# A change to a kernel

A Trainium2 kernel in raw Bass. Each change is traced through the code before it is run; then its result is given, and at the end why.

## The inputs

From the reference program:

~~~python
kernel_name = 'mk_flamingo_gated_d2_seqx_r8_8a2b3d'
~~~

The reference program's inputs, by name, type and shape:

~~~text
x: float32 [16, 64, 256]
ctx_1024: float32 [16, 64, 128]
mask_BxS2_bf1: bool [16, 64]
g_xattn: float32 [2]
g_ffn: float32 [2]
L0_xattn_Wq: float32 [256, 256]
L0_xattn_bq: float32 [256]
L0_xattn_Wk: float32 [128, 256]
L0_xattn_bk: float32 [256]
L0_xattn_Wv: float32 [128, 256]
L0_xattn_bv: float32 [256]
L0_xattn_Wkv_dca: float32 [128, 512]
L0_xattn_bkv_dca: float32 [512]
L0_xattn_qn_w: float32 [16]
L0_xattn_qn_b: float32 [16]
L0_xattn_kn_w: float32 [16]
L0_xattn_kn_b: float32 [16]
L0_xattn_kn_dca_w: float32 [16]
L0_xattn_kn_dca_b: float32 [16]
L0_xattn_Wo: float32 [256, 256]
L0_xattn_bo: float32 [256]
L0_ffn_gate_w: float32 [16, 256]
L0_ffn_Wg: float32 [16, 256, 64]
L0_ffn_Wu: float32 [16, 256, 64]
L0_ffn_Wd: float32 [16, 64, 256]
L0_ffn_sWg: float32 [256, 64]
L0_ffn_sWu: float32 [256, 64]
L0_ffn_sWd: float32 [64, 256]
L0_ffn_shared_gate_w: float32 [256, 1]
L1_xattn_Wq: float32 [256, 2048]
L1_xattn_Wk: float32 [128, 1024]
L1_xattn_Wv: float32 [128, 1024]
L1_xattn_Wo: float32 [2048, 256]
L1_ffn_lut: float32 [16]
L1_ffn_gate_idx: int32 [688, 256]
L1_ffn_up_idx: int32 [688, 256]
L1_ffn_down_idx: int32 [256, 688]
~~~

## The kernel

This version passes the check below. Parts that the changes do not touch are left out, as marked.

~~~python
from contextlib import ExitStack
import numpy as np
import concourse.bass as bass
from concourse import mybir
ALU = mybir.AluOpType
ACT = mybir.ActivationFunctionType
F32 = mybir.dt.float32
F32R = mybir.dt.float32r
BF16 = mybir.dt.bfloat16
I32 = mybir.dt.int32
U32 = mybir.dt.uint32
U8 = mybir.dt.uint8
AX = mybir.AxisListType.X
P = 128
B, S, D = 16, 64, 256
DV = 128
GROUPS = 4
TG = B * S // GROUPS
BG = TG // S
TILES = TG // P
DC = D // P
# ... lines 22 to 26 left out
E, F, TOPK = 16, 64, 4
EC = E * F // P
NL = E + 2
H1, HD1, KV1 = 16, 128, 8
HALF = H1 // 2
PAIRS1 = HALF // 2
HG = H1 // GROUPS
# ... lines 34 to 48 left out
GCW = HG * D + HG // 2 * 2 * DV + HG * D
# ... lines 50 to 58 left out
    def up(self):
        self.n += 1
        return self.sem, 1
    def at(self, g, n):
        return self.sem, g * self.per_group + (n + self.base)
    def last(self, g):
        return self.sem, self.n + self.base
def build(nc, a):
    ctx = ExitStack()
    with ctx:
# ... lines 69 to 74 left out
        ps = ctx.enter_context(nc.psum_tensor("ps", [P, 8, 512], F32))[:]
# ... lines 76 to 79 left out
        ident, parity = const[:, 0:P], const[:, P:P + 2]
# ... lines 81 to 96 left out
        xT_hi = sb("xT_hi", [P, DC, TG], F32R)
        xT_lo = sb("xT_lo", [P, DC, TG], F32R)
# ... lines 99 to 131 left out
        wq_hi, wkv_hi, wkvd_hi, wo_hi = wA(wA_hi)
        wq_lo, wkv_lo, wkvd_lo, wo_lo = wA(wA_lo)
# ... lines 134 to 138 left out
        eg_hi, eu_hi, ed_hi = wB(wB_hi)
        eg_lo, eu_lo, ed_lo = wB(wB_lo)
# ... lines 141 to 144 left out
        sgu_hi, sd_hi, wr_hi = wS(wS_hi)
        sgu_lo, sd_lo, wr_lo = wS(wS_lo)
# ... lines 147 to 153 left out
        const_in, gates_in, x0_in, x_in, ctxT_in, vec_in, lut_in, mask_in = (
            sem(n) for n in ("const_in", "gates_in", "x0_in", "x_in", "ctxT_in", "vec_in", "lut_in", "mask_in"))
        wA1_in, wA2_in, wS_in, sel_in, setup_pool, setup_act, setup_dve, out_done = (
            sem(n) for n in ("wA1_in", "wA2_in", "wS_in", "sel_in", "setup_pool", "setup_act", "setup_dve", "out_done"))
        ident_ready, mask_cleared = sem("ident_ready"), sem("mask_cleared")
        front = signals("front", stat=4, var_ready=1, rstd_ready=1, xn_ready=2, xT_done=1, hi_ready=1, lo_ready=1)
        A = signals("A", dve=5, act=1, ctx_hi=2, ctx_lo=2, kv_done=2, q_done=1, v_ready=2, offset_ready=TILES,
# ... lines 161 to 163 left out
                    o_done=1, x_done=1, prep_hi=1, prep_lo=2)
# ... lines 165 to 169 left out
        padded, sel_ready, vec2_in = sem("padded"), sem("sel_ready"), sem("vec2_in")
        wv_hi_ready, wv_lo_ready = sem("wv_hi_ready"), sem("wv_lo_ready")
        CH = EC + 1
        Bp = signals("B", dve=12, logits_done=1, shifted=1, exp_ready=1, gate_ready=1, comb_ready=2,
                     combT_done=1, combT_hi=1, combT_lo=1, gu_done=CH, tanh_ready=CH, h1=CH, h2=CH, bc_done=CH,
                     h3=CH, h_hi=CH, h_lo=CH, out_done=1, x_done=TILES, join_done=4, join_hi=4, join_lo=4)
        B_prep_in = sem("B_prep_in")
# ... lines 177 to 181 left out
        Dp = signals("D", gu_done=FC, tanh_ready=FC, h1=FC, h3=FC, h_hi=FC, h_lo=FC, out_done=1,
                     x_done=TILES)
        free_at_start = [s.start_at(n) for s, n in ((A["x_done"], 1), (Bp["x_done"], 1), (C["x_done"], 1),
                                                    (Dp["x_done"], 1), (Bp["join_lo"], 1), (Bp["h2"], 3), (Dp["h3"], 3))]
        def front_stats(dve, f, g):
            for t in range(TILES):
                nc.vector.bn_stats(stats[:, t, :], x[:, g * TILES + t, :]).then_inc(*front["stat"].up())
            for t in range(TILES):
                dve.wait_ge(*front["stat"].at(f, t + 1))
                dve.sem_inc(waited, 1)
                nc.vector.bn_aggr(mv[:, t, :], stats[:, t, :]).then_inc(*front["stat"].up())
            dve.wait_ge(*front["stat"].at(f, 4))
            nc.vector.tensor_scalar(ve, mv[:, :, 1], 1e-5, None, ALU.add).then_inc(*front["var_ready"].up())
        def front_norm(dve, f, g):
            dve.wait_ge(*front["rstd_ready"].at(f, 1))
            for t in range(TILES):
                nc.vector.tensor_scalar(xn[:, t, :], x[:, g * TILES + t, :], mv[:, t, 0:1], rstd[:, t:t + 1],
                                        ALU.subtract, ALU.mult).then_inc(*front["xn_ready"].up())
# ... lines 200 to 202 left out
        def front_pool(pool, f):
            pool.wait_ge(*front["var_ready"].at(f, 1))
            nc.gpsimd.tensor_tensor(rstd, ve, expo, ALU.pow).then_inc(*front["rstd_ready"].up())
# ... lines 206 to 224 left out
        def front_pe(pe, f, to):
            pe.wait_ge(*front["xn_ready"].at(f, TILES))
            turn(xn, to).then_inc(*front["xT_done"].up())
        def front_upper(act, f, to, hi=xT_hi):
            act.wait_ge(*front["xT_done"].at(f, 1))
            nc.scalar.copy(split_tokens(hi), ps[:, to, :]).then_inc(*front["hi_ready"].up())
        def front_lower(dve, f, to, hi=xT_hi, lo=xT_lo):
            dve.wait_ge(*front["hi_ready"].at(f, 1))
            nc.vector.tensor_tensor(split_tokens(lo), ps[:, to, :], split_tokens(hi).bitcast(F32),
                                    ALU.subtract).then_inc(*front["lo_ready"].up())
# ... lines 235 to 237 left out
        def after(g):
            return (g + 1) % GROUPS
        def mm3(out, l_hi, l_lo, r_hi, r_lo, start, stop, loose=False):
            for i, (l, r) in enumerate(((l_hi, r_hi), (l_hi, r_lo), (l_lo, r_hi))):
                last = nc.tensor.matmul(out, l, r, start=start and i == 0, stop=stop and i == 2)
            return last
# ... lines 244 to 252 left out
        b_q, b_out = slice(0, D), slice(3 * D, 4 * D)
# ... lines 254 to 263 left out
        aT_hi, aT_lo = (take_r(DC * TG).rearrange("p (c n) -> p c n", c=DC) for _ in range(2))
# ... lines 265 to 267 left out
        FRONT_A, KV, Q_BANK, QT, KT, VALUES, OUT_A = 3, 4, 6, 6, 4, 5, 7
# ... lines 269 to 286 left out
        def rows_by_weights(to, l_hi, l_lo, r_hi, r_lo):
            for t in range(TILES):
                for c in range(DC):
                    tok = slice(t * P, (t + 1) * P)
                    for i, (l, r) in enumerate(((l_hi, r_hi), (l_hi, r_lo), (l_lo, r_hi))):
                        nc.tensor.matmul(ps[:, to, t * D:(t + 1) * D], l[:, c, tok], r[:, c, :],
                                         start=t == 0 and c == 0 and i == 0, stop=False, skip_group_check=True)
        def rows_bias(to, cols_of):
            return nc.tensor.matmul(ps[:, to, :].rearrange("p (t n) -> p t n", t=TILES), bias_sel,
                                    bc_mid(bias_r[:, cols_of], TILES), start=False, stop=True,
                                    skip_group_check=True)
# ... lines 298 to 323 left out
        def pe_A_shift(pe, g, t):
            pe.wait_ge(*A["maxed"].at(g, 2 * t + 2))
            for c in range(2):
                o = ps[:, 2 * t + c, :].rearrange("p (k n) -> p k n", n=S)
                for i, (lo, hi) in enumerate(PARTS):
                    first = 16 * i + 8 * c
                    last = nc.tensor.matmul(o[:, :, lo:hi], ident_A, bc_last(neg_maxA[:, t, first:first + 8], hi - lo),
                                            start=False, stop=True, skip_group_check=True)
            last.then_inc(*A["shifted"].up())
# ... lines 333 to 352 left out
        def act_A_qk(act, n):
            act.wait_ge(*A["qT_done"].at(n, 1))
            for h in range(2):
                nc.scalar.activation(qx[:, :, h, :], ps[:, QT, :].rearrange("p (k n) -> p k n", n=S), ACT.Identity,
                                     scale=q_scale[:, h:h + 1], bias=q_shift[:, h:h + 1]
# ... lines 358 to 372 left out
        def dve_A_scale(dve, n):
# ... lines 374 to 383 left out
            for k, v in enumerate((ps[:, Q_BANK, :].rearrange("p (t n) -> p t n", t=TILES), ps[:, KV:KV + 2, 0:D])):
                if k:
                    dve.wait_ge(*A["v_ready"].at(n, 2))
                nc.vector.tensor_tensor(qk4[:, :, k, :].rearrange("p t (h n) -> p t h n", n=HD0),
                                        v.rearrange("p t (h n) -> p t h n", n=HD0),
                                        r[:, :, k, :].unsqueeze(3).broadcast_to([P, TILES, H0, HD0]),
                                        ALU.mult).then_inc(*A["scaled"].up())
        def dve_A_k(dve, n):
            dve.wait_ge(*A["qT_done"].at(n, 2))
            for i, (lo, hi) in enumerate(PARTS):
                nc.vector.tensor_scalar(kT[:, :, lo:hi], ps[:, KT, :].rearrange("p (k n) -> p k n", n=S)[:, :, lo:hi],
                                        cols[:, 2 + 2 * i:3 + 2 * i], cols[:, 3 + 2 * i:4 + 2 * i],
                                        ALU.mult, ALU.add).then_inc(*A["kT_ready"].up())
        def pe_A_probs(pe, g, t):
            pe.wait_ge(*A["probs_ready"].at(g, 2 * t + 2))
            for k in range(8):
                last = nc.tensor.transpose(ps[:, 2 * t + k // 4, k % 4 * P:(k % 4 + 1) * P],
                                           probs[:, t, 2 * k:2 * k + 2, :].rearrange("p a b -> p (a b)"), ident)
            last.then_inc(*A["pT_done"].up())
        def pe_A_values(pe, g):
            pe.wait_ge(*A["pT_ready"].at(g, TILES))
            pe.wait_ge(*A["v_ready"].at(g, 2))
            pe.wait_ge(*A["x_done"].at(g, 0))
            for i in range(DC * TILES):
                for h in range(2):
# ... lines 409 to 415 stand in the diff
            last.then_inc(*A["pv_done"].up())
# ... lines 417 to 424 stand in the diff
                                 scale=HD0 ** -0.5).then_inc(*A["exp_ready"].up())
        def act_A_probs(act, g, t):
# ... lines 427 to 439 stand in the diff
        def dve_A_top(dve, g, t):
            dve.wait_ge(*A["scores_done"].at(g, 1))
            s = split_tokens(ps[:, 2 * t:2 * t + 2, :]).rearrange("p (k n) -> p k n", n=S)
            for i, (lo, hi) in enumerate(PARTS):
                nc.vector.tensor_reduce(neg_maxA[:, t, 16 * i:16 * i + 16], s[:, :, lo:hi], AX,
                                        ALU.max, negate=True).then_inc(*A["maxed"].up())
        def dve_A_sum(dve, g, t):
            dve.wait_ge(*A["exp_ready"].at(g, t + 1))
            for i, (lo, hi) in enumerate(PARTS):
                nc.vector.tensor_reduce(smA[:, t, 16 * i:16 * i + 16], probs[:, t, :, lo:hi], AX,
                                        ALU.add).then_inc(*A["summed"].up())
            dve.wait_ge(*A["summed"].at(g, 2 * t + 2))
# ... lines 452 to 463 stand in the diff
            pool.wait_ge(*A["recip_ready"].at(g, t + 1))
            for i, (lo, hi) in enumerate(PARTS):
                v = probs[:, t, :, lo:hi]
                nc.gpsimd.tensor_tensor(v, v, bc_last(rcA[:, t, 16 * i:16 * i + 16], hi - lo),
                                        ALU.mult).then_inc(*A["probs_ready"].up())
        def pool_A_prep(pool, g, half):
            pool.wait_ge(*A["prep_hi"].at(g, 1))
            r = slice(half * GB // 2, (half + 1) * GB // 2)
            nc.gpsimd.tensor_tensor(wB_lo[:, bass.ds(g * GB, GB)][:, r], stage[:, r],
                                    wB_hi[:, bass.ds(g * GB, GB)][:, r].bitcast(F32), ALU.subtract
                                    ).then_inc(*A["prep_lo"].up())
        def keep_warm(n, bank):
            for _ in range(n):
                nc.tensor.matmul(ps[:, bank, :], shared_r[:, 0:P], shared_r[:, 0:512], start=True, stop=True)
        def pe_A_start(pe):
            pe.wait_ge(wA_hi_ready, 1)
            keep_warm(5, 0)
# ... lines 481 to 499 left out
        def pe_A(pe, g, more):
# ... lines 501 to 508 left out
            if more:
# ... lines 510 to 515 left out
                front_pe(pe, g + 2, FRONT_A)
            else:
                keep_warm(12, 4)
            pe_A_probs(pe, g, 0)
            if g:
                pe_A_out(pe, g - 1)
            if more:
                pe.wait_ge(*front["lo_ready"].at(g + 2, 1))
            pe_A_probs(pe, g, 1)
            if more:
                pe_A_turn(pe, n)
            else:
                keep_warm(4, 4)
# ... lines 529 to 538 stand in the diff
                nc.scalar.copy(bias_sel[r].rearrange("p (b n) -> p b n", b=2), bc_mid(ident[r, r], 2)
                               ).then_inc(ident_A_ready, 1)
            front_upper(act, 0, FRONT_A)
            nc.scalar.copy(ident_A, ident).then_inc(ident_A_ready, 1)
            act.wait_ge(centred, 6)
            nc.scalar.copy(bias_r[:, 0:3 * D], bias[:, 0:3 * D]).then_inc(bias_hi_ready, 1)
            act.wait_ge(wA2_in, 16)
            nc.scalar.copy(wA_hi[:, NWC + 2 * D:], stage[:, NWC + 2 * D:NWA]).then_inc(wA_hi_ready, 1)
            act.wait_ge(vec2_in, 16)
            nc.scalar.copy(bias_r[:, b_out], bias[:, b_out]).then_inc(bias_hi_ready, 1)
# ... lines 549 to 554 left out
            nc.scalar.copy(wS_hi, wS_in_raw).then_inc(setup_act, 1)
# ... lines 556 to 560 left out
        def act_A(act, g, more):
            n = g + 1
            act_A_exp(act, g, 0)
            act_A_exp(act, g, 1)
            if more:
                front_norm_act(act, g + 2, (g + 2) % GROUPS)
                act_A_square_q(act, n)
                act_A_square_k(act, n)
                front_upper(act, g + 2, FRONT_A)
            if more:
                act_A_guess(act, n)
            act_A_probs(act, g, 0)
            if more:
                act_A_v(act, n)
            act_A_probs(act, g, 1)
            if more:
                act_A_qk(act, n)
            if n + 1 < GROUPS:
                act_A_ctx(act, n + 1)
            act_A_upper(act, g)
            if more:
                act_A_prep(act, n)
# ... lines 583 to 634 left out
        def dve_A(dve, g, more):
# ... lines 636 to 642 left out
            if more:
                dve_A_var(dve, n, (0, 1))
                front_lower(dve, g + 2, FRONT_A)
                dve_A_scale(dve, n)
            if g:
                dve_A_add(dve, g - 1)
            if more:
                dve_A_k(dve, n)
            if n + 1 < GROUPS:
                if g:
                    dve.wait_ge(*A["x_done"].at(g, 0))
                front_stats(dve, g + 3, (g + 3) % GROUPS)
                dve_A_ctx(dve, n + 1)
            if n + 1 == GROUPS:
                dve.wait_ge(setup_act, 1)
                nc.vector.tensor_tensor(wS_lo, wS_in_raw, wS_hi.bitcast(F32), ALU.subtract).then_inc(setup_dve, 1)
                dve.wait_ge(mask_in, 32)
                nc.vector.tensor_copy(mask_n, mask_n8).then_inc(setup_dve, 1)
# ... lines 661 to 669 stand in the diff
            pool.wait_ge(*A["scaled"].at(0, 2))
            for i, r in enumerate((0, LOWER)):
                nc.gpsimd.tensor_copy(sel[r:r + E + 1].rearrange("p k n -> p (k n)"), sel_raw).then_inc(sel_ready, 1)
                pool.wait_ge(sel_ready, i + 1)
# ... lines 674 to 681 left out
        def sp_A(sp, g):
            sp.dma_start(stage[:, 0:GB], a["wB"][bass.ds(g, 1)].rearrange("o p n -> p (o n)")).then_inc(A_prep_in, 16)
            sp.wait_ge(A_prep_in, g * 16 + 16)
            sp.sem_inc(waited, 1)
            sp.wait_ge(*A["prep_lo"].at(g, 2))
            sp.sem_inc(waited, 1)
        take = carver(work)
        lgs = take(TILES * NL).rearrange("p (t n) -> p t n", t=TILES)
        m8, ixf = (take(TILES * 8).rearrange("p (t n) -> p t n", t=TILES) for _ in range(2))
        ix = take(TILES * 8).bitcast(U32).rearrange("p (t n) -> p t n", t=TILES)
        ex, chosen, wsel = (take(TILES * E).rearrange("p (t n) -> p t n", t=TILES) for _ in range(3))
        comb = take(TILES * (E + 1)).rearrange("p (t n) -> p t n", t=TILES)
        eq = take(TILES * E * TOPK).rearrange("p (t n k) -> p t n k", t=TILES, k=TOPK)
        wsum, wrec, whalf, sgate = (take(TILES) for _ in range(4))
        th, h1, h2, h3 = ([take(TG) for _ in range(3)] for _ in range(4))
        take_r = carver(workr)
        h_hi, h_lo = ([take_r(TG) for _ in range(3)] for _ in range(2))
# ... lines 699 to 706 stand in the diff
        wo1 = stage[:, HG * D + HG * DV:GCW].rearrange("p (h n) -> p h n", h=HG)
        JOIN = ((wM_hi, wM_lo), (wM_hi, wM_lo), (wN_hi, wN_lo), (wN_hi, wN_lo))
        def rows_B(k):
            return P if k < EC else F
        def gate_of(k):
# ... lines 712 to 859 stand in the diff
                nc.vector.max(m8[:, t, :], lgs[:, t, 0:E]).then_inc(*Bp["dve"].up())
            dve.wait_ge(*Bp["dve"].last(g))
            nc.vector.tensor_tensor(ex, lgs[:, :, 0:E], m8[:, :, 0:1].broadcast_to([P, TILES, E]),
                                    ALU.subtract).then_inc(*Bp["shifted"].up())
            for t in range(TILES):
                nc.vector.max_index(ix[:, t, :], m8[:, t, :], lgs[:, t, 0:E]).then_inc(*Bp["dve"].up())
            dve.wait_ge(*Bp["dve"].last(g))
            nc.vector.tensor_copy(ixf, ix).then_inc(*Bp["dve"].up())
            dve.wait_ge(*Bp["dve"].last(g))
            nc.vector.tensor_tensor(eq, iota.unsqueeze(1).unsqueeze(3).broadcast_to([P, TILES, E, TOPK]),
                                    ixf[:, :, 0:TOPK].unsqueeze(2).broadcast_to([P, TILES, E, TOPK]),
# ... lines 871 to 876 stand in the diff
            dve.wait_ge(*Bp["dve"].last(g))
            nc.vector.tensor_reduce(wsum, wsel, AX, ALU.add).then_inc(*Bp["dve"].up())
            dve.wait_ge(*Bp["dve"].last(g))
            nc.vector.reciprocal(wrec, wsum).then_inc(*Bp["dve"].up())
            dve.wait_ge(*Bp["dve"].last(g))
            nc.vector.tensor_scalar(whalf, wrec, 0.5, None, ALU.mult).then_inc(*Bp["dve"].up())
            dve.wait_ge(*Bp["dve"].last(g))
# ... lines 884 to 913 stand in the diff
                n = rows_B(k)
                pool.wait_ge(*Bp["h_hi"].at(g, k + 1))
                nc.gpsimd.tensor_tensor(h_lo[k % 3][0:n], h3[k % 3][0:n], h_hi[k % 3][0:n].bitcast(F32),
                                        ALU.subtract).then_inc(*Bp["h_lo"].up())
        def sp_B(sp, g):
            sp.dma_start(stage, a["wC"][bass.ds(g, 1)].rearrange("o p n -> p (o n)")).then_inc(B_prep_in, 16)
            sp.wait_ge(B_prep_in, g * 16 + 16)
            sp.sem_inc(waited, 1)
            sp.wait_ge(*Bp["join_done"].at(g, 4))
            sp.sem_inc(waited, 1)
        take = carver(work)
        qt = take(PAIRS1 * 2 * TG).rearrange("p (j b h n) -> p j b h n", j=PAIRS1, b=BG, h=2)
# ... lines 926 to 964 left out
        def pe_C(pe, g, more):
# ... lines 966 to 1026 left out
            every, first, second = range(HALF), range(HALF // 2), range(HALF // 2, HALF)
# ... lines 1028 to 1073 left out
        def act_C(act, g, more):
            def exps(u, s):
# ... lines 1076 to 1078 left out
                nc.scalar.activation(split_tokens(pC[:, s]), ps[:, 3 + s, :], ACT.Exp,
                                     scale=HD1 ** -0.5).then_inc(*C["exp_ready"].up())
# ... lines 1081 to 1163 left out
        def dve_C(dve, g, more):
# ... lines 1165 to 1175 left out
            def lower_probs(u):
                for s in range(2):
                    dve.wait_ge(*C["pT_hi"].at(g, 2 * u + s + 1))
                    lo, hi = (v.rearrange("p t (j n) -> p t j n", j=PAIRS1)[:, :, 2 * s:2 * s + 2, :]
# ... lines 1180 to 1188 left out
            def add(u):
# ... lines 1190 to 1192 left out
                xg = x[:, bass.ds(g * TILES, TILES), :]
# ... lines 1194 to 1258 left out
        def pool_C(pool, g):
            def scale(u):
# ... lines 1261 to 1317 left out
        def pe_D_gate_up(pe, g, k):
            hi, lo = xT_D(g)
# ... lines 1320 to 1353 left out
        def act_D_tanh(act, g, k):
            n = rows_D(k)
            act.wait_ge(*Dp["gu_done"].at(g, k + 1))
            nc.scalar.activation(fth[k % 3][0:n], gate_of(k)[0:n], ACT.Tanh,
                                 scale=0.5).then_inc(*Dp["tanh_ready"].up())
# ... lines 1359 to 1417 left out
        def _(sp):
# ... lines 1419 to 1440 left out
            sp.dma_start(sel_raw, a["sel"]).then_inc(sel_in, 16)
# ... lines 1442 to 1445 left out
            sp.wait_ge(setup_dve, 6)
# ... lines 1447 to 1452 left out
            for g in range(GROUPS):
                sp_D(sp, g)
            sp.wait_ge(out_done, 16 * GROUPS)
        @block.tensor
# ... lines 1457 to 1471 stand in the diff
            pe_C_start(pe)
            for g in range(GROUPS - 1):
                pe_C(pe, g, True)
            pe_C(pe, GROUPS - 1, False)
# ... lines 1476 to 1478 left out
        def _(act):
            act.wait_ge(centred, 3)
            nc.scalar.copy(wA_hi[:, 0:NWC], stage[:, 0:NWC]).then_inc(wA_hi_ready, 1)
# ... lines 1482 to 1485 left out
            r = slice(NWC, NWC + 2 * D)
            nc.scalar.copy(wA_hi[:, r], stage[:, r]).then_inc(wv_hi_ready, 1)
            act.wait_ge(const_in, 16)
            act.wait_ge(gates_in, 16)
# ... lines 1490 to 1499 stand in the diff
            nc.scalar.copy(ident_r, ident).then_inc(ident_ready, 1)
            act_C_start(act)
            for g in range(GROUPS - 1):
                act_C(act, g, True)
            act_C(act, GROUPS - 1, False)
            for g in range(GROUPS):
                act_D(act, g, g + 1 < GROUPS)
        @block.vector
        def _(dve):
            for signal, n in free_at_start:
# ... lines 1510 to 1522 stand in the diff
                nc.vector.memset(w, 0.0).then_inc(setup_dve, 1)
            dve.wait_ge(mask_cleared, 1)
            front_stats(dve, 9, 1)
# ... lines 1526 to 1532 left out
        def _(pool):
            nc.gpsimd.memset(expo, -0.5).then_inc(setup_pool, 1)
            nc.gpsimd.memset(workAr[:, 0:4 * TG].bitcast(F32), 0.0).then_inc(setup_pool, 1)
            for v in v2:
                nc.gpsimd.memset(v.rearrange("p t k h n -> p (t k h n)"), 0.0).then_inc(setup_pool, 1)
            pool.wait_ge(setup_pool, 4)
# ... lines 1539 to 1545 stand in the diff
            pool.wait_ge(*Bp["x_done"].at(GROUPS, 0))
            for g in range(GROUPS - 1):
                pool_C(pool, g)
# ... lines 1549 to 1554 left out
def laid_out(i):
    f = {}
    f["x"] = i["x"].reshape(GROUPS * TILES, P, D)
    c = i["ctx_1024"].reshape(B * S, DV)
    f["ctx_T"] = c.T
    f["ctx_n"] = c.reshape(GROUPS * TILES, P, DV)
# ... lines 1561 to 1588 left out
    up = [i[n].T.reshape(DC, P, GROUPS, IG).transpose(2, 1, 0, 3).reshape(GROUPS, P, -1)
          for n in ("L1_ffn_gate_idx", "L1_ffn_up_idx")]
# ... lines 1591 to 1603 left out
    sel = np.zeros((E + 1, EC + 1, P), np.float32)
# ... lines 1605 to 1621 left out
~~~

## The check

Each version is built for the chip and then run in the instruction-level simulator with its race detector on. The run must end, and the outputs must be finite and agree with the reference within bounds. A version can fail by a data race, a semaphore race, a deadlock, NaN or inf, wrong values, a read of memory that it has not written, or a refusal by the build. The simulator fills memory that was never written with NaN and refuses most reads of bytes that still belong to an earlier tile. The race detector takes semaphore waits and drains, with what follows from them, as order. Queue order serves between TensorE's matmuls and transposes, except in the row-tile case below; on another engine it does not order a compute instruction's write after an earlier compute instruction's read, whatever the distance. It also counts as data races, when nothing orders them, two engines on one PSUM bank and 32-partition quadrant, reads included; two matmuls from different row tiles of one tiling mode into one bank and quadrant; and two Pool instructions in which different Q7 cores both read or both write the same 16 partitions, the cores being counted from each operand's start partition. A wait on an engine's compute instruction covers its earlier compute instructions. Most reads of SBUF or PSUM bytes last written under another tensor's name are refused, padding included.

## Change 1, to the kernel above

~~~diff
--- before.py
+++ after.py
@@ -409,7 +409,7 @@
                     for p in range(PAIRS0):
                         for b in range(2):
                             r = slice(S * b, S * b + S)
-                            last = nc.tensor.matmul(ps[32 * p:32 * p + 32, VALUES + 2 * b, i * S:(i + 1) * S],
+                            last = nc.tensor.matmul(ps[32 * p:32 * p + 32, values_bank(g, b), i * S:(i + 1) * S],
                                                     v2[g % 2][r, i % TILES, i // TILES * PAIRS0 + p, h],
                                                     pT[r, p // 2, p % 2 * 4 + i, h * S:(h + 1) * S],
                                                     start=i == 0 and h == 0, stop=h == 1, skip_group_check=True)
@@ -417,8 +417,8 @@
         def pe_A_out(pe, g):
             pe.wait_ge(*A["an_hi"].at(g, 1))
             pe.wait_ge(*A["an_lo"].at(g, 1))
-            rows_by_weights(OUT_A, aT_hi, aT_lo, wo_hi, wo_lo)
-            rows_bias(OUT_A, b_out).then_inc(*A["o_done"].up())
+            rows_by_weights(out_bank(g), aT_hi, aT_lo, wo_hi, wo_lo)
+            rows_bias(out_bank(g), b_out).then_inc(*A["o_done"].up())
         def act_A_exp(act, g, t):
             act.wait_ge(*A["shifted"].at(g, t + 1))
             nc.scalar.activation(split_tokens(probs[:, t]), split_tokens(ps[:, 2 * t:2 * t + 2, :]), ACT.Exp,
@@ -427,13 +427,18 @@
             act.wait_ge(*A["pT_done"].at(g, t + 1))
             nc.scalar.copy(split_tokens(pT[:, t]), split_tokens(ps[:, 2 * t:2 * t + 2, :])
                            ).then_inc(*A["pT_ready"].up())
-        def attended():
-            return ps[:, VALUES:VALUES + 3:2, 0:DC * P].rearrange("p b (i n) -> p b i n", n=S)
+        def values_bank(g, b):
+            return VALUES + 2 * b if g + 1 < GROUPS else 2 + b
+        def out_bank(g):
+            return OUT_A if g + 1 < GROUPS else 3
+        def attended(g):
+            first, last = values_bank(g, 0), values_bank(g, 1)
+            return ps[:, first:last + 1:last - first, 0:DC * P].rearrange("p b (i n) -> p b i n", n=S)
         def by_batch(v):
             return split_tokens(v).rearrange("p (i b n) -> p b i n", b=2, n=S)
         def act_A_upper(act, g):
             act.wait_ge(*A["pv_done"].at(g, 1))
-            nc.scalar.copy(by_batch(aT_hi), attended()).then_inc(*A["an_hi"].up())
+            nc.scalar.copy(by_batch(aT_hi), attended(g)).then_inc(*A["an_hi"].up())
         def act_A_prep(act, g):
             act.wait_ge(A_prep_in, g * 16 + 16)
             nc.scalar.copy(wB_hi[:, bass.ds(g * GB, GB)], stage[:, 0:GB]).then_inc(*A["prep_hi"].up())
@@ -452,12 +457,12 @@
             nc.vector.reciprocal(rcA[:, t, :], smA[:, t, :]).then_inc(*A["recip_ready"].up())
         def dve_A_lower(dve, g):
             dve.wait_ge(*A["an_hi"].at(g, 1))
-            nc.vector.tensor_tensor(by_batch(aT_lo), attended(), by_batch(aT_hi).bitcast(F32),
+            nc.vector.tensor_tensor(by_batch(aT_lo), attended(g), by_batch(aT_hi).bitcast(F32),
                                     ALU.subtract).then_inc(*A["an_lo"].up())
         def dve_A_add(dve, g):
             dve.wait_ge(*A["o_done"].at(g, 1))
             xg = x[:, g * TILES:(g + 1) * TILES, :]
-            nc.vector.scalar_tensor_tensor(out=xg, in0=ps[:, OUT_A, :].rearrange("p (t n) -> p t n", t=TILES),
+            nc.vector.scalar_tensor_tensor(out=xg, in0=ps[:, out_bank(g), :].rearrange("p (t n) -> p t n", t=TILES),
                                            scalar=tg[:, 0:1], in1=xg, op0=ALU.mult,
                                            op1=ALU.add).then_inc(*A["x_done"].up())
         def pool_A_scale(pool, g, t):
@@ -529,10 +534,6 @@
             pe_A_values(pe, g)
             if more:
                 pe_A_scores(pe, n)
-        def pe_A_end(pe):
-            keep_warm(8, 0)
-            pe_A_out(pe, GROUPS - 1)
-            keep_warm(9, 0)
         def act_A_start(act):
             for half in range(2):
                 r = slice(half * S, half * S + S)
@@ -661,9 +662,9 @@
                 nc.vector.memset(ones_row, 1.0).then_inc(setup_dve, 1)
                 nc.vector.memset(mask_rows, 0.0).then_inc(mask_cleared, 1)
         def pool_A_start(pool):
-            front_pool(pool, 0)
             nc.gpsimd.memset(comb_rows.bitcast(F32), 0.0).then_inc(padded, 1)
             nc.gpsimd.memset(sel.rearrange("p k n -> p (k n)").bitcast(F32), 0.0).then_inc(padded, 1)
+            front_pool(pool, 0)
             front_pool_offset(pool, 1)
             pool.wait_ge(sel_in, 16)
             pool.wait_ge(padded, 2)
@@ -699,8 +700,6 @@
         comb_rows = take_r(TG)
         combT_hi, combT_lo = comb_rows[0:E + 1], comb_rows[LOWER:LOWER + E + 1]
         sel = take_r((EC + 1) * P).rearrange("p (k n) -> p k n", k=EC + 1)
-        logits = ps[:, 2, 0:TILES * NL]
-        combT = ps[0:E + 1, 6, TG:2 * TG]
         wqT, wkT = stage[:, 0:HG * D].rearrange("p (h n) -> p h n", h=HG), \
             stage[:, HG * D:HG * D + HG // 2 * DV].rearrange("p (h n) -> p h n", h=HG // 2)
         wvT = stage[:, HG * D + HG // 2 * DV:HG * D + HG * DV].rearrange("p (h n) -> p h n", h=HG // 2)
@@ -712,148 +711,244 @@
             return ps[:, (3, 4, 1)[k % 3], 0:TG]
         def up_of(k):
             return ps[:, (3, 4, 1)[k % 3], TG:2 * TG]
-        def up_B(k):
-            return up_of(k) if k < EC else gate_of(k)[F:2 * F]
         def spread_of(k):
             return ps[:, (5, 2)[k % 2], 0:TG]
-        def pe_B(pe, g):
+        def gate_B(g, k):
+            bank = (6, 5, 4, 1, 0, 3, 1, 4, 3)[k] if g == 0 else (3, 4, 1)[k % 3]
+            return ps[:, bank, 0:TG]
+        def up_B(g, k):
+            bank = (6, 5, 4, 1, 0, 3, 1, 4, 3)[k] if g == 0 else (3, 4, 1)[k % 3]
+            return ps[:, bank, TG:2 * TG] if k < EC else ps[F:2 * F, bank, 0:TG]
+        def logits_B(g):
+            return ps[:, 2 if g else 4, 0:TILES * NL]
+        def combT_B(g):
+            return ps[0:E + 1, 6, TG:2 * TG]
+        def pe_B_logits(pe, g):
             x_split(pe, 4 + g)
             for t in range(TILES):
                 for c in range(DC):
-                    last = mm3(logits[:, t * NL:(t + 1) * NL], xT_hi[:, c, t * P:(t + 1) * P],
+                    last = mm3(logits_B(g)[:, t * NL:(t + 1) * NL], xT_hi[:, c, t * P:(t + 1) * P],
                                xT_lo[:, c, t * P:(t + 1) * P], wr_hi[:, c, :], wr_lo[:, c, :], c == 0, c == DC - 1)
             last.then_inc(*Bp["logits_done"].up())
-            def gate_up(k):
-                pe.wait_ge(*Bp["h2"].at(g, k - 2))
-                if k < EC:
-                    col = slice(k % 2 * P, k % 2 * P + P)
-                    for o, w_hi, w_lo in ((gate_of(k), eg_hi, eg_lo), (up_of(k), eu_hi, eu_lo)):
-                        for c in range(DC):
-                            last = mm3(o, w_hi[:, k // 2, c, col],
-                                       w_lo[:, k // 2, c, col], xT_hi[:, c, :], xT_lo[:, c, :], c == 0, c == DC - 1)
-                else:
+        def pe_B_gate_up(pe, g, k):
+            pe.wait_ge(*Bp["h2"].at(g, k - 2))
+            if k < EC:
+                col = slice(k % 2 * P, k % 2 * P + P)
+                for o, w_hi, w_lo in ((gate_B(g, k), eg_hi, eg_lo), (up_B(g, k), eu_hi, eu_lo)):
                     for c in range(DC):
-                        last = mm3(gate_of(k), sgu_hi[:, c, :], sgu_lo[:, c, :], xT_hi[:, c, :],
-                                   xT_lo[:, c, :], c == 0, c == DC - 1)
-                last.then_inc(*Bp["gu_done"].up())
-            def spread(k):
-                if k >= 2:
-                    pe.wait_ge(*Bp["h3"].at(g, k - 1))
-                o = spread_of(k)
-                nc.tensor.matmul(o, sel[:, k, :], comb_rows, start=True, stop=True).then_inc(*Bp["bc_done"].up())
-            def down(k):
-                pe.wait_ge(*Bp["h_hi"].at(g, k + 1))
-                pe.wait_ge(*Bp["h_lo"].at(g, k + 1))
-                d_hi, d_lo = (ed_hi[:, k // 2, k % 2, :], ed_lo[:, k // 2, k % 2, :]) if k < EC else (sd_hi, sd_lo)
-                for t in range(TILES):
-                    last = mm3(ps[:, 6 + t, 0:D], h_hi[k % 3][:, t * P:(t + 1) * P],
-                               h_lo[k % 3][:, t * P:(t + 1) * P], d_hi, d_lo, k == 0, k == EC)
-                return last
-            def join(r):
-                if r == 0:
-                    pe.wait_ge(B_prep_in, g * 16 + 16)
-                pe.wait_ge(*Bp["join_lo"].at(g, r))
-                for i in range(2):
-                    h = 2 * (r % 2) + i
-                    for c in range(DC) if r < 2 else ():
-                        last = nc.tensor.matmul(ps[:, 0, i * D + c * DV:i * D + (c + 1) * DV],
-                                                wqT[:, h, c * P:(c + 1) * P], wkT[:, h // 2, :], start=True, stop=True)
-                    if r >= 2:
-                        last = nc.tensor.matmul(ps[:, 0, i * D:(i + 1) * D], wvT[:, h // 2, :],
-                                                wo1[:, h, :], start=True, stop=True)
-                last.then_inc(*Bp["join_done"].up())
-            gate_up(0)
-            gate_up(1)
-            join(0)
-            gate_up(2)
+                        last = mm3(o, w_hi[:, k // 2, c, col],
+                                   w_lo[:, k // 2, c, col], xT_hi[:, c, :], xT_lo[:, c, :], c == 0, c == DC - 1)
+            else:
+                for c in range(DC):
+                    last = mm3(gate_B(g, k), sgu_hi[:, c, :], sgu_lo[:, c, :], xT_hi[:, c, :],
+                               xT_lo[:, c, :], c == 0, c == DC - 1)
+            last.then_inc(*Bp["gu_done"].up())
+        def pe_B_comb(pe, g):
             pe.wait_ge(*Bp["x_done"].at(g, 0))
             pe.wait_ge(*Bp["comb_ready"].at(g, 2))
             for t in range(TILES):
-                last = nc.tensor.transpose(combT[:, t * P:(t + 1) * P], comb[:, t, :], ident)
+                last = nc.tensor.transpose(combT_B(g)[:, t * P:(t + 1) * P], comb[:, t, :], ident)
             last.then_inc(*Bp["combT_done"].up())
-            gate_up(3)
-            pe.wait_ge(*Bp["combT_hi"].at(g, 1))
-            pe.wait_ge(*Bp["combT_lo"].at(g, 1))
-            spread(0)
-            spread(1)
-            join(1)
-            gate_up(4)
-            down(0)
-            spread(2)
-            down(1)
-            spread(3)
+        def pe_B_spread(pe, g, k):
+            if k == 0:
+                pe.wait_ge(*Bp["combT_hi"].at(g, 1))
+                pe.wait_ge(*Bp["combT_lo"].at(g, 1))
+            if k >= 2:
+                pe.wait_ge(*Bp["h3"].at(g, k - 1))
+            o = spread_of(k)
+            nc.tensor.matmul(o, sel[:, k, :], comb_rows, start=True, stop=True).then_inc(*Bp["bc_done"].up())
+        def pe_B_down(pe, g, k):
+            pe.wait_ge(*Bp["h_hi"].at(g, k + 1))
+            pe.wait_ge(*Bp["h_lo"].at(g, k + 1))
+            d_hi, d_lo = (ed_hi[:, k // 2, k % 2, :], ed_lo[:, k // 2, k % 2, :]) if k < EC else (sd_hi, sd_lo)
+            for t in range(TILES):
+                last = mm3(ps[:, 6 + t, 0:D], h_hi[k % 3][:, t * P:(t + 1) * P],
+                           h_lo[k % 3][:, t * P:(t + 1) * P], d_hi, d_lo, k == 0, k == EC)
+            if k == EC:
+                last.then_inc(*Bp["out_done"].up())
+        def pe_B_join(pe, g, r):
+            if r == 0:
+                pe.wait_ge(B_prep_in, g * 16 + 16)
+            pe.wait_ge(*Bp["join_lo"].at(g, r))
+            for i in range(2):
+                h = 2 * (r % 2) + i
+                for c in range(DC) if r < 2 else ():
+                    last = nc.tensor.matmul(ps[:, 0, i * D + c * DV:i * D + (c + 1) * DV],
+                                            wqT[:, h, c * P:(c + 1) * P], wkT[:, h // 2, :], start=True, stop=True)
+                if r >= 2:
+                    last = nc.tensor.matmul(ps[:, 0, i * D:(i + 1) * D], wvT[:, h // 2, :],
+                                            wo1[:, h, :], start=True, stop=True)
+            last.then_inc(*Bp["join_done"].up())
+        def pe_AB(pe):
+            a, g = GROUPS - 1, 0
+            pe.wait_ge(setup_dve, 6)
+            pe.wait_ge(setup_act, 1)
+            pe_B_logits(pe, g)
+            pe_A_shift(pe, a, 0)
+            pe_A_shift(pe, a, 1)
+            pe.wait_ge(*A["an_lo"].at(a - 1, 1))
+            pe.wait_ge(*A["prep_lo"].at(0, 2))
+            pe_B_gate_up(pe, g, 0)
+            pe_A_out(pe, a - 1)
+            pe_B_gate_up(pe, g, 1)
+            pe.wait_ge(*A["prep_lo"].at(1, 2))
+            pe.wait_ge(*Bp["dve"].at(g, 1))
+            pe_B_gate_up(pe, g, 2)
+            pe_A_probs(pe, a, 0)
+            pe_A_probs(pe, a, 1)
+            pe.wait_ge(*A["pT_ready"].at(a, 1))
+            pe_B_gate_up(pe, g, 3)
+            pe_A_values(pe, a)
+            pe_B_comb(pe, g)
+            pe.wait_ge(*A["prep_lo"].at(2, 2))
+            pe_B_gate_up(pe, g, 4)
+            pe.wait_ge(sel_ready, 2)
+            pe.wait_ge(*Bp["h2"].at(g, 3))
+            pe_B_spread(pe, g, 0)
+            pe.wait_ge(*A["an_lo"].at(a, 1))
+            pe_B_spread(pe, g, 1)
+            pe_A_out(pe, a)
+            pe.wait_ge(*A["x_done"].at(a, 0))
+            pe_B_down(pe, g, 0)
+            pe_B_spread(pe, g, 2)
+            pe.wait_ge(*A["x_done"].at(GROUPS, 0))
+            for k in range(5, EC):
+                if k == 6:
+                    pe.wait_ge(*A["prep_lo"].at(3, 2))
+                pe_B_gate_up(pe, g, k)
+                if k == 5:
+                    pe.wait_ge(*Bp["h2"].at(g, 5))
+                pe_B_join(pe, g, k - 5)
+                pe_B_down(pe, g, k - 4)
+                pe_B_spread(pe, g, k - 2)
+            pe_B_gate_up(pe, g, EC)
+            pe.wait_ge(*Bp["join_lo"].at(g, 3))
+            front_pe(pe, 5, 0)
+            for k in range(EC - 4, EC - 1):
+                pe_B_down(pe, g, k)
+                pe_B_spread(pe, g, k + 2)
+            pe.wait_ge(*front["lo_ready"].at(5, 1))
+            pe_B_join(pe, g, 3)
+            pe_B_down(pe, g, EC - 1)
+            pe_B_down(pe, g, EC)
+        def pe_B(pe, g):
+            pe_B_logits(pe, g)
+            pe_B_gate_up(pe, g, 0)
+            pe_B_gate_up(pe, g, 1)
+            pe_B_join(pe, g, 0)
+            pe_B_gate_up(pe, g, 2)
+            pe_B_comb(pe, g)
+            pe_B_gate_up(pe, g, 3)
+            pe_B_spread(pe, g, 0)
+            pe_B_spread(pe, g, 1)
+            pe_B_join(pe, g, 1)
+            pe_B_gate_up(pe, g, 4)
+            pe_B_down(pe, g, 0)
+            pe_B_spread(pe, g, 2)
+            pe_B_down(pe, g, 1)
+            pe_B_spread(pe, g, 3)
             for k in range(5, EC + 1):
-                gate_up(k)
+                pe_B_gate_up(pe, g, k)
                 if k == 5:
-                    join(2)
+                    pe_B_join(pe, g, 2)
                 if k == EC:
                     pe.wait_ge(*Bp["join_lo"].at(g, 3))
                     front_pe(pe, 5 + g, 0)
-                down(k - 3)
-                spread(k - 1)
-            down(EC - 2)
-            spread(EC)
+                pe_B_down(pe, g, k - 3)
+                pe_B_spread(pe, g, k - 1)
+            pe_B_down(pe, g, EC - 2)
+            pe_B_spread(pe, g, EC)
             pe.wait_ge(*front["lo_ready"].at(5 + g, 1))
-            join(3)
-            down(EC - 1)
-            down(EC).then_inc(*Bp["out_done"].up())
-        def act_B(act, g):
-            def tanh(k):
-                act.wait_ge(*Bp["gu_done"].at(g, k + 1))
-                n = rows_B(k)
-                nc.scalar.activation(th[k % 3][0:n], gate_of(k)[0:n], ACT.Tanh,
-                                     scale=0.5).then_inc(*Bp["tanh_ready"].up())
-            def upper(k):
-                act.wait_ge(*Bp["h3"].at(g, k + 1))
-                n = rows_B(k)
-                nc.scalar.copy(h_hi[k % 3][0:n], h3[k % 3][0:n]).then_inc(*Bp["h_hi"].up())
-            def join(r):
-                act.wait_ge(*Bp["join_done"].at(g, r + 1))
-                w = JOIN[r][0][:, bass.ds(g * HG + 2 * (r % 2), 2), :]
-                nc.scalar.copy(w, ps[:, 0, :].rearrange("p (h n) -> p h n", h=2)).then_inc(*Bp["join_hi"].up())
-            tanh(0)
+            pe_B_join(pe, g, 3)
+            pe_B_down(pe, g, EC - 1)
+            pe_B_down(pe, g, EC)
+        def act_B_tanh(act, g, k):
+            act.wait_ge(*Bp["gu_done"].at(g, k + 1))
+            n = rows_B(k)
+            nc.scalar.activation(th[k % 3][0:n], gate_B(g, k)[0:n], ACT.Tanh,
+                                 scale=0.5).then_inc(*Bp["tanh_ready"].up())
+        def act_B_router(act, g):
             act.wait_ge(*Bp["shifted"].at(g, 1))
             nc.scalar.activation(ex, ex, ACT.Exp).then_inc(*Bp["exp_ready"].up())
             nc.scalar.activation(sgate, lgs[:, :, E], ACT.Tanh, scale=0.5).then_inc(*Bp["gate_ready"].up())
-            tanh(1)
-            join(0)
-            tanh(2)
+        def act_B_comb(act, g):
             act.wait_ge(*Bp["combT_done"].at(g, 1))
-            nc.scalar.copy(combT_hi, combT).then_inc(*Bp["combT_hi"].up())
-            upper(0)
+            nc.scalar.copy(combT_hi, combT_B(g)).then_inc(*Bp["combT_hi"].up())
+        def act_B_upper(act, g, k):
+            act.wait_ge(*Bp["h3"].at(g, k + 1))
+            n = rows_B(k)
+            nc.scalar.copy(h_hi[k % 3][0:n], h3[k % 3][0:n]).then_inc(*Bp["h_hi"].up())
+        def act_B_join(act, g, r):
+            act.wait_ge(*Bp["join_done"].at(g, r + 1))
+            w = JOIN[r][0][:, bass.ds(g * HG + 2 * (r % 2), 2), :]
+            nc.scalar.copy(w, ps[:, 0, :].rearrange("p (h n) -> p h n", h=2)).then_inc(*Bp["join_hi"].up())
+        def act_AB(act):
+            a, g = GROUPS - 1, 0
+            nc.scalar.preload_act_table_set("exp_and_others")
+            act_A_exp(act, a, 0)
+            act_A_exp(act, a, 1)
+            act_B_tanh(act, g, 0)
+            act_B_tanh(act, g, 1)
+            act_B_router(act, g)
+            act_B_tanh(act, g, 2)
+            act_A_probs(act, a, 0)
+            act_A_probs(act, a, 1)
+            act_B_tanh(act, g, 3)
+            act_A_upper(act, a)
+            act_B_comb(act, g)
+            act_B_upper(act, g, 0)
+            act_B_tanh(act, g, 4)
+            act_B_upper(act, g, 1)
+            for k in range(5, EC):
+                act_B_tanh(act, g, k)
+                act_B_upper(act, g, k - 3)
+                act_B_join(act, g, k - 5)
+            act_B_tanh(act, g, EC)
+            front_upper(act, 5, 0)
+            for k in range(EC - 3, EC + 1):
+                act_B_upper(act, g, k)
+            act_B_join(act, g, 3)
+        def act_B(act, g):
+            act_B_tanh(act, g, 0)
+            act_B_router(act, g)
+            act_B_tanh(act, g, 1)
+            act_B_join(act, g, 0)
+            act_B_tanh(act, g, 2)
+            act_B_comb(act, g)
+            act_B_upper(act, g, 0)
             for k in range(3, EC + 1):
-                tanh(k)
-                upper(k - 2)
+                act_B_tanh(act, g, k)
+                act_B_upper(act, g, k - 2)
                 if k in (3, 5):
-                    join(k // 2)
+                    act_B_join(act, g, k // 2)
             front_upper(act, 5 + g, 0)
-            upper(EC - 1)
-            upper(EC)
-            join(3)
-        def dve_B(dve, g):
-            front_stats(dve, 5 + g, after(g))
-            def gated(k):
-                n = rows_B(k)
-                dve.wait_ge(*Bp["tanh_ready"].at(g, k + 1))
-                nc.vector.scalar_tensor_tensor(out=h1[k % 3][0:n], in0=th[k % 3][0:n], scalar=1.0,
-                                               in1=gate_of(k)[0:n], op0=ALU.add,
-                                               op1=ALU.mult).then_inc(*Bp["h1"].up())
-                dve.wait_ge(*Bp["h1"].at(g, k + 1))
-                nc.vector.tensor_tensor(h2[k % 3][0:n], h1[k % 3][0:n], up_B(k), ALU.mult).then_inc(*Bp["h2"].up())
-            def weighted(k):
-                n = rows_B(k)
-                dve.wait_ge(*Bp["h2"].at(g, k + 1))
-                dve.wait_ge(*Bp["bc_done"].at(g, k + 1))
-                nc.vector.tensor_tensor(h3[k % 3][0:n], h2[k % 3][0:n], spread_of(k)[0:n],
-                                        ALU.mult).then_inc(*Bp["h3"].up())
-            def join(r):
-                dve.wait_ge(*Bp["join_hi"].at(g, r + 1))
-                hi, lo = (w[:, bass.ds(g * HG + 2 * (r % 2), 2), :] for w in JOIN[r])
-                nc.vector.tensor_tensor(lo, ps[:, 0, :].rearrange("p (h n) -> p h n", h=2),
-                                        hi.bitcast(F32), ALU.subtract).then_inc(*Bp["join_lo"].up())
+            act_B_upper(act, g, EC - 1)
+            act_B_upper(act, g, EC)
+            act_B_join(act, g, 3)
+        def dve_B_gated(dve, g, k):
+            n = rows_B(k)
+            dve.wait_ge(*Bp["tanh_ready"].at(g, k + 1))
+            nc.vector.scalar_tensor_tensor(out=h1[k % 3][0:n], in0=th[k % 3][0:n], scalar=1.0,
+                                           in1=gate_B(g, k)[0:n], op0=ALU.add,
+                                           op1=ALU.mult).then_inc(*Bp["h1"].up())
+            dve.wait_ge(*Bp["h1"].at(g, k + 1))
+            nc.vector.tensor_tensor(h2[k % 3][0:n], h1[k % 3][0:n], up_B(g, k), ALU.mult).then_inc(*Bp["h2"].up())
+        def dve_B_weighted(dve, g, k):
+            n = rows_B(k)
+            dve.wait_ge(*Bp["h2"].at(g, k + 1))
+            dve.wait_ge(*Bp["bc_done"].at(g, k + 1))
+            nc.vector.tensor_tensor(h3[k % 3][0:n], h2[k % 3][0:n], spread_of(k)[0:n],
+                                    ALU.mult).then_inc(*Bp["h3"].up())
+        def dve_B_join(dve, g, r):
+            dve.wait_ge(*Bp["join_hi"].at(g, r + 1))
+            hi, lo = (w[:, bass.ds(g * HG + 2 * (r % 2), 2), :] for w in JOIN[r])
+            nc.vector.tensor_tensor(lo, ps[:, 0, :].rearrange("p (h n) -> p h n", h=2),
+                                    hi.bitcast(F32), ALU.subtract).then_inc(*Bp["join_lo"].up())
+        def dve_B_logits(dve, g):
             dve.wait_ge(*Bp["logits_done"].at(g, 1))
-            nc.vector.tensor_copy(lgs, logits.rearrange("p (t n) -> p t n", t=TILES)
+            nc.vector.tensor_copy(lgs, logits_B(g).rearrange("p (t n) -> p t n", t=TILES)
                                   ).then_inc(*Bp["dve"].up())
+        def dve_B_choice(dve, g):
             dve.wait_ge(*Bp["dve"].last(g))
             dve.sem_inc(waited, 1)
             for t in range(TILES):
@@ -871,6 +966,7 @@
                                     ALU.is_equal).then_inc(*Bp["dve"].up())
             dve.wait_ge(*Bp["dve"].last(g))
             nc.vector.tensor_reduce(chosen, eq, AX, ALU.add).then_inc(*Bp["dve"].up())
+        def dve_B_weights(dve, g):
             dve.wait_ge(*Bp["dve"].last(g))
             dve.wait_ge(*Bp["exp_ready"].at(g, 1))
             nc.vector.tensor_tensor(wsel, ex, chosen, ALU.mult).then_inc(*Bp["dve"].up())
@@ -884,30 +980,74 @@
             nc.vector.tensor_tensor(comb[:, :, 0:E], wsel, bc_last(whalf, E), ALU.mult).then_inc(*Bp["comb_ready"].up())
             dve.wait_ge(*Bp["gate_ready"].at(g, 1))
             nc.vector.tensor_scalar(comb[:, :, E], sgate, 0.25, 0.25, ALU.mult, ALU.add).then_inc(*Bp["comb_ready"].up())
-            gated(0)
-            gated(1)
-            join(0)
+        def dve_B_comb(dve, g):
             dve.wait_ge(*Bp["combT_hi"].at(g, 1))
-            nc.vector.tensor_tensor(combT_lo, combT, combT_hi.bitcast(F32),
+            nc.vector.tensor_tensor(combT_lo, combT_B(g), combT_hi.bitcast(F32),
                                     ALU.subtract).then_inc(*Bp["combT_lo"].up())
-            gated(2)
-            weighted(0)
-            front_norm(dve, 5 + g, after(g))
-            for k in range(3, EC + 1):
-                weighted(k - 2)
-                gated(k)
-                if k in (3, 5):
-                    join(k // 2)
-            weighted(EC - 1)
-            front_lower(dve, 5 + g, 0)
-            weighted(EC)
-            join(3)
+        def dve_B_add(dve, g):
             dve.wait_ge(*Bp["out_done"].at(g, 1))
             for t in range(TILES):
                 xt = x[:, g * TILES + t, :]
                 nc.vector.scalar_tensor_tensor(out=xt, in0=ps[:, 6 + t, 0:D], scalar=tg[:, 1:2], in1=xt,
                                                op0=ALU.mult, op1=ALU.add).then_inc(*Bp["x_done"].up())
             dve.wait_ge(*Bp["x_done"].at(g, TILES))
+        def dve_AB(dve):
+            a, g = GROUPS - 1, 0
+            dve_A_top(dve, a, 0)
+            dve_B_logits(dve, g)
+            dve_A_top(dve, a, 1)
+            dve_A_lower(dve, a - 1)
+            dve_A_sum(dve, a, 0)
+            dve_A_sum(dve, a, 1)
+            dve_B_choice(dve, g)
+            dve_A_add(dve, a - 1)
+            dve_B_weights(dve, g)
+            dve_B_gated(dve, g, 0)
+            dve_B_gated(dve, g, 1)
+            dve_B_gated(dve, g, 2)
+            front_stats(dve, 5, 1)
+            dve_A_lower(dve, a)
+            dve_B_comb(dve, g)
+            dve_B_weighted(dve, g, 0)
+            dve_B_gated(dve, g, 3)
+            dve_B_weighted(dve, g, 1)
+            dve_B_gated(dve, g, 4)
+            front_norm(dve, 5, 1)
+            dve_A_add(dve, a)
+            for k in range(5, EC):
+                dve_B_weighted(dve, g, k - 3)
+                dve_B_gated(dve, g, k)
+                dve_B_join(dve, g, k - 5)
+            dve_B_weighted(dve, g, EC - 3)
+            dve_B_gated(dve, g, EC)
+            front_lower(dve, 5, 0)
+            dve_B_weighted(dve, g, EC - 2)
+            dve_B_weighted(dve, g, EC - 1)
+            dve_B_weighted(dve, g, EC)
+            dve_B_join(dve, g, 3)
+            dve_B_add(dve, g)
+        def dve_B(dve, g):
+            front_stats(dve, 5 + g, after(g))
+            dve_B_logits(dve, g)
+            dve_B_choice(dve, g)
+            dve_B_weights(dve, g)
+            dve_B_gated(dve, g, 0)
+            dve_B_gated(dve, g, 1)
+            dve_B_join(dve, g, 0)
+            dve_B_comb(dve, g)
+            dve_B_gated(dve, g, 2)
+            dve_B_weighted(dve, g, 0)
+            front_norm(dve, 5 + g, after(g))
+            for k in range(3, EC + 1):
+                dve_B_weighted(dve, g, k - 2)
+                dve_B_gated(dve, g, k)
+                if k in (3, 5):
+                    dve_B_join(dve, g, k // 2)
+            dve_B_weighted(dve, g, EC - 1)
+            front_lower(dve, 5 + g, 0)
+            dve_B_weighted(dve, g, EC)
+            dve_B_join(dve, g, 3)
+            dve_B_add(dve, g)
         def pool_B(pool, g):
             front_pool(pool, 5 + g)
             for k in range(EC + 1):
@@ -1457,15 +1597,10 @@
         def _(pe):
             pe.wait_ge(const_in, 16)
             pe_A_start(pe)
-            for g in range(GROUPS):
-                pe_A(pe, g, g + 1 < GROUPS)
-            pe_A_end(pe)
-            pe.wait_ge(*A["prep_lo"].at(GROUPS, 0))
-            pe.wait_ge(setup_dve, 6)
-            pe.wait_ge(setup_act, 1)
-            pe.wait_ge(sel_ready, 2)
-            pe.wait_ge(*A["x_done"].at(GROUPS, 0))
-            for g in range(GROUPS):
+            for g in range(GROUPS - 1):
+                pe_A(pe, g, True)
+            pe_AB(pe)
+            for g in range(1, GROUPS):
                 pe_B(pe, g)
             pe.wait_ge(*Bp["x_done"].at(GROUPS, 0))
             pe.wait_ge(ident_ready, 1)
@@ -1490,10 +1625,10 @@
             nc.scalar.activation(tg, gates, ACT.Tanh).then_inc(tg_ready, 1)
             nc.scalar.preload_act_table_set("natural_log_exp_and_others")
             act_A_start(act)
-            for g in range(GROUPS):
-                act_A(act, g, g + 1 < GROUPS)
-            act.wait_ge(*A["x_done"].at(GROUPS, 0))
-            for g in range(GROUPS):
+            for g in range(GROUPS - 1):
+                act_A(act, g, True)
+            act_AB(act)
+            for g in range(1, GROUPS):
                 act_B(act, g)
             act.wait_ge(setup_dve, 6)
             act.wait_ge(*Bp["x_done"].at(GROUPS, 0))
@@ -1510,13 +1645,10 @@
                 dve.sem_inc(signal, n)
             dve_A_start(dve)
             dve.wait_ge(tg_ready, 1)
-            for g in range(GROUPS):
-                dve_A(dve, g, g + 1 < GROUPS)
-            dve_A_lower(dve, GROUPS - 1)
-            dve_A_add(dve, GROUPS - 1)
-            dve.wait_ge(*A["x_done"].at(GROUPS, 0))
-            dve.wait_ge(const_in, 16)
-            for g in range(GROUPS):
+            for g in range(GROUPS - 1):
+                dve_A(dve, g, True)
+            dve_AB(dve)
+            for g in range(1, GROUPS):
                 dve_B(dve, g)
             pad = [w[:, :, INTER:FC * P].bitcast(F32) for w in (fg_hi, fg_lo, fu_hi, fu_lo)]
             for w in pad:
@@ -1539,7 +1671,6 @@
             pool_A_start(pool)
             for g in range(GROUPS):
                 pool_A(pool, g, g + 1 < GROUPS)
-            pool.wait_ge(*A["x_done"].at(GROUPS, 0))
             for g in range(GROUPS):
                 pool_B(pool, g)
             pool.wait_ge(setup_dve, 6)
~~~

### Trace

1. The diff in order.
 - `pe_A_values`, `pe_A_out`, `attended` and `dve_A_add` take banks from `values_bank` and `out_bank`: 5, 7 and 7 for g<3, and 2, 3 and 3 for g=3.
 - `pe_A_end` goes. In `pool_A_start` the two `padded` memsets move in front of `front_pool(pool, 0)`.
 - `logits` and `combT` become `logits_B` (bank 4 for g=0, else 2) and `combT_B` (bank 6, upper half). `gate_B`/`up_B` use banks 6,5,4,1,0,3,1,4,3 for k=0..8 at g=0.
 - The B bodies are split into functions. `pe_AB`, `act_AB` and `dve_AB` interleave A group 3 with B group 0.
 - Three `A["x_done"].at(GROUPS, 0)` waits go (act, dve, pool), as does dve's `const_in` wait. The PE waits for `prep_lo`, `setup_dve`, `setup_act`, `sel_ready` and `x_done` move inside `pe_AB`.

2. Slices. `ps[:, first:last + 1:last - first, ...]` is 5:8:2 for g<3 and 2:4:1 for g=3, two banks each. In `pe_A_values` the two row halves (b=0, 1) still go to two different banks, so no two row tiles share one. The helper names are defined before any block calls them.

3. A group 3's start in `pe_AB`. Logits go to bank 4. Its last A use is K transposed, which `dve_A_k` of n=3 reads. `pe_A_values(2)` waited for `pT_ready` of both tiles, and act issues that after `act_A_v(3)`. Group 3's scores, which read kT, are issued before the logits, though their wait is left out. `start=False` shifts in banks 0-3 are untouched by a clear in bank 4. `dve_B_logits` sits between `dve_A_top` 0 and 1. PE issues logits before either shift, so there is no cycle.

4. Banks of B gates 0 to 4.
 - k=0, bank 6: q transposed, read by `act_A_qk(3)`. PE waits `an_lo.at(2, 1)`, which follows act's later `act_A_upper(2)`.
 - k=1, bank 5: values of g=2, closed by the same wait.
 - k=2, bank 4: logits, closed by `Bp["dve"].at(g, 1)`, the increment of the lgs copy.
 - k=3, bank 1, and k=4, bank 0: transposed probs of tile 0, closed by `pT_ready.at(a, 1)`.
 - Values of g=3 in banks 2 and 3: tile 1's probs, closed by `pT_ready.at(g, TILES)`.

5. Does `pe_B_comb` write bank 6 while gate 0 is still read there? `comb_ready` comes before `dve_B_gated(0)`, so it does not help. But `gate_up(3)` came first with `h2.at(0, 1)`. The base is 3, so this is value 4, one real h2, and gated(0) is finished, tanh(0) before it. Bank 6 is free.

6. The rest of g=0.
 - Spread 0 in bank 5 waits `h2.at(g, 3)`, so gate 1 was read.
 - Spread 1 in bank 2 and `pe_A_out(3)` in bank 3 wait `an_lo.at(a, 1)`.
 - Down 0 writes banks 6 and 7. `combT_lo` was waited at spread 0, and bank 7's add(2) is covered by `x_done.at(3, 0)` in `pe_A_values`.
 - Gate 5 in bank 3 waits `x_done.at(4, 0)`, which is add(3).
 - Gates 6, 7, 8 reuse banks of k=3, 2, 5, with waits for 4, 5, 6 real h2. Enough.
 - Join 0 in bank 0 waits `h2.at(g, 5)`, which is gated(4).

7. Is the g=1 start covered? Its gate 0 uses bank 3, last used by k=8 under the new table, while `h2.at(1, -2)` is 9-2+3=10, seven real ones, only k=6. That wait alone is short. However, `pe_B_down(EC)` stands before it in PE order and waits `h_hi` 9, hence h3 of k=8, hence its h2 and tanh. The suspicion closes there. Logits of g=1 in bank 2 follow weighted(7) by the same chain.

8. Buffers with k%3. New DVE order is `weighted(k - 3)` then `gated(k)`, both on h2[k%3]: read, then write. Act now runs upper(k-3) after tanh(k), so `tanh_ready` no longer proves weighted(k-3) finished. Is the write after the read ordered? Between them is `dve.wait_ge(*Bp["h1"].at(g, k + 1))`, on a DVE instruction issued after weighted(k-3), and such a wait covers earlier ones. Closed.
 h3, h_hi and h_lo: spread(k) follows down(k-2) on PE throughout `pe_AB`. Down waits h_hi and h_lo, so bc_done orders weighted(k) after the readers of k-3. th and h1: `gate_up(k)` waits for h2 of k-3.

9. Removed waits.
 - front_stats(5, 1) reads x group 1, written by DVE's add(1). The Vector page warns that same-engine read-after-write needs a wait. Later DVE completion waits such as `Bp["dve"].last` cover it.
 - Constants on dve: logits_done follows PE's own `const_in` wait.
 - comb_rows: the pool memsets now precede `rstd_ready` of f=0, which everybody follows. This orders act's copy into `combT_hi` and the zero rows that the spreads read. sel is covered by `sel_ready`.
 - wM/wN writes by joins follow `x_done.at(4, 0)` on PE before join 0.
 - `pool_B(0)` rewrites rstd after var_ready 5. DVE issued it after front_lower(4), which waited through act and PE for the old readers.
 - B scratch: the DVE setup readers are before `setup_dve` 6, which PE waits before logits. Storage of A's scratch is left out.

10. Cycles. PE reaches gate 3 needing h2 1: DVE needs o_done(2), issued after gate 0, and exp_ready, after tanh(1), after gate 1. `probs_ready` needs DVE sums, which precede choice. Act runs probs after tanh(2), whose gate is before PE's probs.
 Middle, k=5: DVE weighted(2) needs spread 2, already issued. PE's x_done wait needs front_norm(5), which needs pool's front_pool(5) after pool_A(3), then add(3). Both are free.
 Tail: PE waits join_lo 3 (DVE at k=7, needing spread 4 from k=6), then front_pe in bank 0. Act does front_upper, then upper 5 to 8, then join 3. DVE lowers before weighted 6, whose spread follows down 4. All advance. `front["lo_ready"]` 5 comes before join 3 in bank 0.

11. Expert weights. Chunk k//2 is read at k=0, 2, 4, 6 behind `prep_lo` of 0, 1, 2, 3. The layout inside `wB` is left out, but `bass.ds(g * GB, GB)` and the `k // 2` index agree with four chunks. `stage` is reloaded by sp_B only after prep_lo of the last group. Setup increments come in dve_A at g=2, still called with `more` True.

12. `preload_act_table_set("exp_and_others")`: by the Trainium skill's ScalarE page that set holds exp, tanh and fillers such as copy, enough for act_AB.

13. Nothing found stays open in the printed lines. The riskiest new access is the h2[k%3] write right behind weighted(k-3), closed by the h1 wait. Next is gate 0 of g=1 in bank 3, closed by down(8). Left-out aliasing is the residual risk. The forecast is a pass.

Verdict before the run: it passes the check (chance of passing: 80 in 100).

### Result

The version passed the check. It also gave the right result on a Trainium2 chip.

## Why change 1 passed

A near version failed with a data race:

~~~text
RaceCondition: Single-core race (core 0)
WRITE(xT_hi) without proper synchronization with prior op READ(xT_hi) which is PE instruction #873, but this WRITE is only synchronized with PE instructions through #870.
Prior Instruction I-1175 :  PE Matmult out=[dt.float32@ps_set+1536:[[4096, 128], [1, 256]]] in=[dt.float32r@xT_hi_set:[[512, 128], [1, 256]], dt.float32r@wS_lo_set:[[548, 128], [1, 128]]] start_tensor_calc=False stop_tensor_calc=False tile_size=(128, 128) tile_position=(0, 0) 
Current Instruction I-3945 : ACT TensorCopy wait:S[front_xT_done]>=6 out=[dt.float32r@xT_hi_set:[[512, 128], [1, 512]]] in=[dt.float32@ps_set:[[4096, 128], [1, 512]]]  update:S[front_hi_ready]++1
~~~

From that version to this one (the hunks that bear on the fault; 3 others are left out):

~~~diff
--- before.py
+++ after.py
@@ -815,10 +817,12 @@
                     pe.wait_ge(*A["prep_lo"].at(3, 2))
                 pe_B_gate_up(pe, g, k)
+                if k == 5:
+                    pe.wait_ge(*Bp["h2"].at(g, 5))
                 pe_B_join(pe, g, k - 5)
                 pe_B_down(pe, g, k - 4)
                 pe_B_spread(pe, g, k - 2)
+            pe_B_gate_up(pe, g, EC)
             pe.wait_ge(*Bp["join_lo"].at(g, 3))
             front_pe(pe, 5, 0)
-            pe_B_gate_up(pe, g, EC)
             for k in range(EC - 4, EC - 1):
                 pe_B_down(pe, g, k)
@@ -900,6 +904,6 @@
                 act_B_upper(act, g, k - 3)
                 act_B_join(act, g, k - 5)
+            act_B_tanh(act, g, EC)
             front_upper(act, 5, 0)
-            act_B_tanh(act, g, EC)
             for k in range(EC - 3, EC + 1):
                 act_B_upper(act, g, k)
~~~

The easiest place to break is the reuse of `xT_hi`. In `act_AB`, `front_upper(act, 5, 0)` overwrites it, and its only printed wait is `front["xT_done"].at(f, 1)`, value 6 for f=5. `pe_B_gate_up(pe, g, EC)` reads `xT_hi` and `xT_lo` for the shared expert.

In this version that call stands before `front_pe(pe, 5, 0)`, whose `turn` raises `xT_done`. TensorE matmuls complete in program order (tensor engine page), and by the stated check a wait on a compute instruction covers its engine's earlier compute instructions. Value 6 therefore proves those reads over. `act_B_tanh(act, g, EC)`, now ahead of `front_upper`, waits `gu_done` 9 as well. `front_lower` writes `xT_lo` only after `hi_ready`, so it inherits the order.

The near version issued `pe_B_gate_up(pe, g, EC)` after `front_pe`. Its message names the pair: the ACT copy waiting `S[front_xT_done]>=6` against PE #873, covered only through #870. #873 has a `wS_lo` operand and writes at 1536, bank 3, which is `gate_B(0, 8)`; it is the `l_lo, r_hi` product at c=0. The decisive rule, that a semaphore orders nothing issued after its increment, comes from the code and the message. The `h2` wait added at k=5 and the 3 hunks left out also differ, and they were not run separately.

The trace in hindsight. Steps 4 to 7 closed the PSUM moves, recounted: banks 6,5,4,1,0,3,1,4,3, and value 10 (seven real) for `h2.at(1, -2)`. Step 8 closed the k%3 buffers.

The trace never asked who still reads `xT_hi` or `xT_lo` when `front_upper` and `front_lower` overwrite them, although this is the access the near run broke. Step 10 followed the same tail only for cycles, and step 13 ranked the h2 write riskiest.

Step 9 rested partly on left-out setup and scratch lines, step 3 on unprinted scores code, step 11 on the left-out `wB` layout. The pass settles these doubts for the simulator; the chip run gave the right result.

To carry over. When work is reordered around a prefetch that reuses an operand buffer, check that every matmul reading the old contents is issued before the instruction whose semaphore releases the overwrite.
